# A change to a kernel

A Trainium2 kernel in raw Bass. Each change is traced through the code before it is run; then its result is given, and at the end why.

## The inputs

From the reference program:

~~~python
kernel_name = 'mk_gps_d1_gnn_r8_a2d5f0'
~~~

The reference program's inputs, by name, type and shape:

~~~text
x: float32 [1250, 512]
src: int32 [20000]
dst: int32 [20000]
L0_gnn_W1: float32 [512, 512]
L0_gnn_b1: float32 [512]
L0_gnn_W2: float32 [512, 512]
L0_gnn_b2: float32 [512]
L0_mix_Wq: float32 [512, 512]
L0_mix_Wk: float32 [512, 512]
L0_mix_Wv: float32 [512, 512]
L0_mix_W1: float32 [512, 512]
L0_mix_W2: float32 [512, 512]
L0_ffn_gate_weight: float32 [1, 512, 8]
L0_ffn_experts: float32 [8, 512, 512]
~~~

## The kernel

This version passes the check below. Parts that the changes do not touch are left out, as marked.

~~~python
from contextlib import ExitStack
import numpy as np
import concourse.bass as bass
from concourse import mybir
ALU = mybir.AluOpType
ACT = mybir.ActivationFunctionType
F32 = mybir.dt.float32
F32R = mybir.dt.float32r
BF16 = mybir.dt.bfloat16
F16 = mybir.dt.float16
I32 = mybir.dt.int32
I16 = mybir.dt.int16
# ... lines 13 to 15 left out
N, D, E = 1250, 512, 20000
NE, TOPK = 8, 1250 // 8
TT = 125
NT = N // TT
C = D // 128
ET = 125
NE_T = E // ET
W = 17
# ... lines 24 to 32 left out
WARM, WARMER = 12, 8
CHUNKS = [(0, 416), (416, 832), (832, N)]
PARTS = [(0, 1), (1, 2), (2, 3), (3, 5), (5, 8), (8, NT)]
ON_ACT = (4, 6, 7, 9)
ON_DVE = (0, 1, 2, 3, 5, 8)
LN_EPS, CLIP_EPS, SINKHORN = 1e-5, 1e-6, 8
SLOT = 128
REST = 32
# ... lines 41 to 46 stand in the diff
WAYS = 2 ** RADIX
LANES = WAYS - 1
HALF = NT // 2
MASKED = [(0, 6), (6, NT)]
TP = NE_T // 2
EARLY = 2
CUTS = (slice(0, 112), slice(112, TT))
KB = 1024
def psum_plan():
    uses, filled, readers, turn = {}, [0] * 8, [[] for _ in range(8)], {}
    def use(name, banks, *read_by):
        k = turn.get(banks, 0)
        turn[banks] = k + 1
        b = banks[k % len(banks)]
        uses[name] = (b, filled[b] + 1, readers[b])
        filled[b] += 1
        readers[b] = list(read_by)
    low, high = (0, 1, 2, 3), (4, 5, 6, 7)
    def turned(i):
        if i < NT:
# ... lines 67 to 72 stand in the diff
    for c in range(C):
        use(f"mp{c}", (4, 5, 6), ("mph_ready", c + 1), ("mpl_ready", c + 1))
        if c == 0:
            use("kmt", (7,), ("diag_ready", 1))
        if c == 1:
            use("kmb", (7,), ("k_shift", NT))
# ... lines 79 to 101 left out
    for ch in range(3):
        for f in range(C):
            n = ch * C + f + 1
            use(f"z{ch}_{f}", (low, high, low)[ch], ("zh_ready", n), ("zl_ready", n))
    for i in range(NT):
        use(f"h2_{i}", high, ("h2h_ready", i + 1), ("h2l_ready", i + 1))
    for i in range(NT + 1):
        if i < NT:
# ... lines 110 to 116 stand in the diff
        use(f"sink{r}", (3, 0), ("p_ready", r + 2) if r + 1 < SINKHORN else ("ind_ready", 1))
    for r in range(len(SHIFTS)):
        use(f"rad{r}", (1, 2), ("count_read", r + 1))
    use("rank", (4,), ("tie_ready", 1))
    use("order", (5,), ("place_ready", 1))
    use("slots", (6,), ("idx_ready", 1))
    use("gates", (7,), ("gate_ready", 1))
    for j, c in enumerate(COLUMNS):
# ... lines 125 to 132 stand in the diff
    column, n = {}, 0
    for s in range(VISITS[0]):
        column[0, s] = n
# ... lines 136 to 172 left out
def gps_block(nc, x_in, src_t, dst_t, rows_in, gW1T, gb1, gW2T, gb2, WqT, WkT, Wv, mW1, mW2T,
              gate_w, experts, out):
    plan = psum_plan()
    scratch = nc.dram_tensor("scratch", [N, 2 * D], F32).ap()
    with ExitStack() as ctx:
        base = nc.sbuf_base + (-nc.sbuf_base) % 32
        def at(name, shape, dt, off):
            return nc.alloc_sbuf_tensor_at(name, shape, dt, offset=base + int(off * KB))
        areas = {"a": [197 * KB, int(207.8 * KB)], "p": [125 * KB, 135 * KB], "k": [120 * KB, 125 * KB],
                 "c": [int(161.5 * KB), 173 * KB], "m": [int(189.5 * KB), 197 * KB]}
        def small(name, shape, dt, area):
            size = int(np.prod(shape[1:])) * mybir.dt.size(dt)
            off = areas[area][0]
            areas[area][0] += size + (-size) % 32
            assert areas[area][0] <= areas[area][1], (name, areas[area])
            return at(name, shape, dt, off / KB)
# ... lines 189 to 198 left out
        K = at("K", [128, NT, D], F32, 0)
# ... lines 200 to 223 left out
        AC = at("AC", [128, 2, N - CHUNKS[2][0]], F32R, 192.75)
        Y = at("Y", [128, NT, D], F32, 137.25)
        YT = at("YT", [128, 2, C, TT + 3], F32, 157.5)
        YX = at("YX", [128, RING, 2, D], F32, 137.25)
        FTH, FTL = pair("FT", [128, 2, C, SLOT], 125, 4)
        FTR = at("FTR", [128, C, SLOT], F32, 133)
        FO = at("FO", [128, 4, D], F32, 100)
# ... lines 231 to 237 stand in the diff
        below = small("below", [128, NB], F32, "k")
        EDGE = at("EDGE", [128, 2, NE_T], I32, 121)
        KEYS = at("KEYS", [128, 2, NE_T], F32, 117)
# ... lines 241 to 244 left out
        ESUM = small("ESUM", [128, D], F32, "p")
        ident = small("ident", [128, 128], F32, "a")
        ones = small("ones", [128, 128], F32, "a")
        tri = small("tri", [128, 128], F32, "a")
        iota = small("iota", [128, 128], F16, "a")
        places = small("places", [128, HOTW], F16, "a")
# ... lines 251 to 256 stand in the diff
        RING_S = at("RING_S", [128, RING_B, 128], BF16, 125)
        RING_D = at("RING_D", [128, RING_B, W * NT], BF16, 129)
        start = small("start", [128, NB + 1], F32, "a")
# ... lines 260 to 266 left out
        rstd = small("rstd", [128, 4, NT], F32, "a")
        away = small("away", [128, NT], F32, "a")
        rmax = small("rmax", [128, NT], F32, "a")
        rsum = small("rsum", [128, 2, NT], F32, "a")
# ... lines 271 to 279 stand in the diff
        tri16 = small("tri16", [128, 128], BF16, "c")
        lane = small("lane", [128, LANES], I32, "c")
        ctab = small("ctab", [128, len(SHIFTS), LANES], I32, "c")
# ... lines 283 to 286 left out
        before = small("before", [128, NE, NT + 1], BF16, "c")
# ... lines 288 to 303 left out
        gate = small("gate", [128, 3, NT], BF16, "c")
        gres = small("gres", [128, 2, NT], F32, "c")
        gh = small("gh", [128, 3, NT], BF16, "c")
        tokv = small("tokv", [128, 3, NC], F32, "c")
# ... lines 308 to 312 left out
        PLACE = small("PLACE", [128, NC, NT], F16, "m")
        GATE = small("GATE", [128, 3, NC, NT], BF16, "m")
        PS = [ctx.enter_context(nc.psum_tensor(f"ps{b}", [128, 512], F32)) for b in range(8)]
        def view(name, chunks=C):
            return PS[plan[name][0]].rearrange("p (c t) -> p c t", c=chunks)
        full = [sem(f"bank_full{b}") for b in range(8)]
# ... lines 319 to 325 stand in the diff
            "k_stored kmax_step diag_ready rmax_ready q_exp q_ready k_shift k_exp eh_ready el_ready "
            "esum_step krs_ready e_used vph_ready vpl_ready th_ready tl_ready cph_ready "
            "cpl_ready zero_ready keys_ready again_chain marked visited adj_hi q_inv qth_ready qtl_ready mix_added flag_in "
# ... lines 329 to 335 stand in the diff
        again_used = [sem(f"again_used{s}") for s in range(AGAIN)]
        splits = {"wk": (RAW_K, WKH, WKL), "w2": (RAW_2, W2H, W2L), "w1": (RAW_A, W1H, W1L),
                  "wv": (RAW_A, WVH, WVL), "wq": (RAW_A, WQH, WQL), "g1": (RAW_A, G1H, G1L),
                  "g2": (RAW_G2, G2H, G2L)}
# ... lines 340 to 352 left out
        def reads(eng, name):
            eng.wait_ge(full[plan[name][0]], plan[name][1])
# ... lines 355 to 364 left out
        def counts_of(g):
            lo, hi = group(g)
            return PS[4 + g % 2][0:TT, 0:NT * (hi - lo)].rearrange("p (d k) -> p k d", k=NT)
        def column(j):
            return slice(COLUMNS[j], COLUMNS[j] + 1)
        block = ctx.enter_context(nc.Block())
        @block.sync
        def _(sp):
            def rows(w):
                return w.rearrange("(c p) f -> p c f", p=128)
            def tiles(a, i, n=1):
                return a[TT * i:TT * (i + n), :].rearrange("(i p) f -> p i f", p=TT)
            def load_x(part):
                lo, hi = PARTS[part]
                for p in CUTS:
                    sp.dma_start(X[p, lo:hi, :], tiles(x_in, lo, hi - lo)[p]).then_inc(ld_x[part], 16)
            def load_wk(c):
                sp.dma_start(RAW_K[:, c, :], WkT[128 * c:128 * (c + 1), :]).then_inc(ld_wk[c], 16)
            def load_weight(name, w):
                sp.dma_start(splits[name][0][:], rows(w)).then_inc(loads[name], 16)
            load_x(0)
# ... lines 386 to 391 stand in the diff
                load_x(part)
            sp.dma_start(ROWS[0:TP], rows_in).then_inc(loads["edges"], 16)
            load_weight("w2", mW2T)
            load_weight("w1", mW1)
            for last, name, w in (("w1", "wv", Wv), ("wv", "wq", WqT), ("wq", "g1", gW1T)):
                sp.wait_ge(*hi_of(last, C - 1))
                for c in range(C):
                    sp.wait_ge(*lo_of(last, c))
                load_weight(name, w)
                if name == "wq":
                    sp.wait_ge(done["esum_step"], NT)
                    sp.wait_ge(done["eh_ready"], NT)
                    sp.wait_ge(done["el_ready"], NT)
                    for p in CUTS:
                        sp.dma_start(X[p], tiles(x_in, 0, NT)[p]).then_inc(loads["x_again"], 16)
            sp.wait_ge(done["cpl_ready"], C)
            sp.dma_start(bias[0][0:TT, :], gb1.rearrange("(a f) -> a f", a=1).broadcast_to([TT, D])).then_inc(loads["b1"], 16)
            sp.wait_ge(done["mix_added"], NT)
            load_weight("g2", gW2T)
            sp.dma_start(EDGE[0:ET, 0, :], src_t).then_inc(loads["pairs"], 16)
            sp.dma_start(EDGE[0:ET, 1, :], dst_t).then_inc(loads["pairs"], 16)
            sp.dma_start(bias[1][0:TT, :], gb2.rearrange("(a f) -> a f", a=1).broadcast_to([TT, D])).then_inc(loads["b2"], 16)
            def store_x(i):
                sp.wait_ge(done["x_final"], i + 1)
                for p in CUTS:
                    sp.dma_start(tiles(out, i)[p], X[p, i:i + 1, :]).then_inc(done["st_out"], 16)
                    sp.dma_start(tiles(scratch, i)[p, :, D:2 * D], X[p, i:i + 1, :]).then_inc(done["st_scratch"], 16)
            def store_y(i):
                sp.wait_ge(done["y_ready"], i + 1)
                for p in CUTS:
                    sp.dma_start(tiles(scratch, i)[p, :, 0:D], Y[p, i:i + 1, :]).then_inc(done["st_scratch"], 16)
            def load_expert(e):
                sp.dma_start(RAW_E[e][:], rows(experts[e])).then_inc(loads[f"exp{e}"], 16)
            reads(sp, f"h2_{NT - 1}")
            sp.wait_ge(done["h2_biased"], NT)
            sp.wait_ge(done["zl_ready"], 3 * C)
            sp.dma_start(gw[:], rows(gate_w[0])).then_inc(loads["gate"], 16)
# ... lines 429 to 433 left out
            reads(sp, f"o{NT - 1}")
            for e in range(EARLY, NE - 1):
                load_expert(e)
# ... lines 437 to 446 stand in the diff
        def _(pool):
            count = [0]
            def link(ins):
                count[0] += 1
                ins.then_inc(done["pool_chain"], 1)
                pool.wait_ge(done["pool_chain"], count[0])
            link(nc.gpsimd.memset(ones[:], 1.0))
# ... lines 454 to 463 left out
            def split_lo(name, c):
                raw, hi, lo = splits[name]
                pool.wait_ge(*hi_of(name, c))
                nc.gpsimd.tensor_tensor(lo[:, c, :], raw[:, c, :], hi[:, c, :].bitcast(F32),
                                        ALU.subtract).then_inc(done["w_lo_pool"], 1)
            def rest_of_x(i):
                pool.wait_ge(done["xnh_ready"], i + 1)
                nc.gpsimd.tensor_tensor(XNL[0:TT, i, :], XF[0:TT, i, :], XNH[0:TT, i, :].bitcast(F32),
                                        ALU.subtract).then_inc(done["xnl_ready"], 1)
# ... lines 473 to 488 left out
            for s in range(VISITS[1]):
                n = sum(s < x for x in VISITS[1:])
                o = COLUMN[1, s]
                ins = nc.gpsimd.iota(first[:, o:o + n], [[W * NT, n]], base=W * NT, channel_multiplier=0,
# ... lines 493 to 495 left out
            ins.then_inc(done["ranges"], 1)
# ... lines 497 to 510 left out
            pool.wait_ge(done["st_scratch"], 2 * 16 * len(CUTS) * NT)
            pool.wait_ge(done["from_ready"], 1)
            def gather(j):
                nc.gpsimd.indirect_dma_start(
                    out=YX[0:SLOT, j % RING].rearrange("p a f -> p (a f)"), out_offset=None, in_=scratch,
                    in_offset=bass.IndirectOffsetOnAxis(ap=idx[0:SLOT, 0, column(j)].bitcast(U32), axis=0)).then_inc(gathered[j % RING], 16)
            for j in range(RING):
                gather(j)
            pool.wait_ge(done["st_out"], 16 * len(CUTS) * NT)
            for j in range(NC):
                pool.wait_ge(done["fo_ready"], j + 1)
# ... lines 522 to 528 left out
        def _(pe):
            def opens(name):
                for what, value in plan[name][2]:
                    pe.wait_ge(done[what], value)
                return PS[plan[name][0]]
            def closes(name, ins):
                ins.then_inc(full[plan[name][0]], 1)
            def visits(unit, n):
                for v in VISITS_AT.get((unit, n), ()):
# ... lines 538 to 546 left out
                    pe.matmul(PS[4 + g % 2][0:TT, o:o + width(b)], hot_s(v)[:, 0:TT], hot_d(v, width(b)), start=(s == 0),
                              stop=(s == VISITS[b] - 1), skip_group_check=True).then_inc(done["visited"], 1)
            def terms(ps, stationary, moving, first=True, last=True, between=None, at=1, before=None, unit=None, base=0):
                pairs = [(a, b, c) for c in range(C) for a, b in ((0, 0), (0, 1), (1, 0))]
# ... lines 551 to 565 left out
            def rows_of(t):
                return lambda c: t[:, c, :]
# ... lines 568 to 570 left out
            def warm(n):
                for _ in range(n):
                    pe.matmul(PS[plan["k0"][0]][:, 0:500], HOT_D[:, 0:128], HOT_D[:, 500:1000], start=True, stop=True)
            warm(WARM)
            pe.wait_ge(done["consts"], 1)
            def turn_x(i):
                pe.wait_ge(*xf_of(i))
                opens(f"xt{i}")
                ps = view(f"xt{i}")
                for c in range(C):
                    mm = pe.transpose(ps[:, c, 0:TT], XF[0:TT, i, 128 * c:128 * (c + 1)], ident[0:TT, 0:TT])
                closes(f"xt{i}", mm)
# ... lines 583 to 589 stand in the diff
                kw = dict(between=lambda: turn_x(inside[0]), at=inside[1]) if inside else {}
                tile_product(f"k{i}", i, WKH, WKL, before=wk_ready if i == 0 else None, **kw)
                if i >= 2 and i != 3 and i + 2 < NT:
                    turn_x(i + 2)
            def peak_rows():
                pe.wait_ge(done["diag_ready"], 1)
                closes("kmb", pe.matmul(opens("kmb")[0:TT, :], ones[:, 0:TT], diag[:].rearrange("p c f -> p (c f)"),
# ... lines 597 to 600 left out
            for c in range(C):
# ... lines 602 to 605 left out
                product(f"mp{c}", ps[:], (block_of(W1H, c), block_of(W1L, c)), (rows_of(W2H), rows_of(W2L)), before=add_one,
                        between=peak_rows if c == 1 else None, at=8)
# ... lines 608 to 613 left out
            def tile_ranks():
                pe.wait_ge(done["touched"], 1)
                ps = opens("ranks")[0:TP, 0:2 * NB].rearrange("p (h b) -> p h b", h=2)
                for h in range(2):
                    pe.matmul(ps, tri[0:TP, 0:TP], touch[0:TP, h:h + 1, :].broadcast_to([TP, 2, NB]), start=(h == 0), stop=False,
                              skip_group_check=True)
                closes("ranks", pe.matmul(ps[:, 1, :], ident[0:TP, 0:TP], touch[0:TP, 0, :], start=False, stop=True,
                                          skip_group_check=True))
# ... lines 622 to 699 left out
            def count_again():
# ... lines 701 to 704 left out
                def tiles_again(g, n, opening):
                    for a in range(AGAIN):
                        pe.wait_ge(again[a], g * rounds + n + 1)
                        pe.matmul(ps[:, 0:HOTW], HOT_S[0:ET, a, 0:TT], HOT_D[0:ET, HOTW * a:HOTW * (a + 1)],
                                  start=(opening and a == 0), stop=False, skip_group_check=True).then_inc(again_used[a], 1)
                with pe.Fori(0, NG) as g:
# ... lines 711 to 714 left out
                    pe.matmul(ps[:, 0:2], zero[0:1, 0:TT], zero[0:1, 0:2], start=False, stop=True,
                              skip_group_check=True).then_inc(done["again_full"], 1)
# ... lines 717 to 749 left out
            pe.wait_ge(*lo_of("g2", C - 1))
# ... lines 751 to 754 left out
            def turn_y(i):
                pe.wait_ge(done["y_ready"], i + 1)
                opens(f"yt{i}")
                for c in range(C):
                    mm = pe.transpose(view(f"yt{i}")[:, c, 0:TT], Y[0:TT, i, 128 * c:128 * (c + 1)], ident[0:TT, 0:TT])
                closes(f"yt{i}", mm)
            def turn_last():
                i = NT - 1
                pe.wait_ge(done["x_final"], NT)
                opens(f"yt{i}")
# ... lines 765 to 776 stand in the diff
                for c in range(C):
                    mm = pe.matmul(ps, YT[:, i % 2, c, 0:TT], gw[:, c, :], start=(c == 0), stop=(c == C - 1))
                if i == NT - 1:
                    closes("last", mm)
                elif i == NT - 2:
                    closes("logits", mm)
                else:
                    mm.then_inc(done["yt_used"], 1)
            def collect(i):
# ... lines 786 to 795 stand in the diff
                        pe.matmul(ps, AT[0:TT, k, t], h[0:TT, k, :], start=(k == 0 and n == 0), stop=False)
                if i == 0:
                    pe.wait_ge(done["h2l_ready"], NT)
# ... lines 799 to 804 left out
                with pe.Else():
                    pe.nop()
                pe.matmul(ps, AT[0:TT, NT - 1, t], H2H[0:TT, NT - 1, :], start=False, stop=False)
                closes(f"o{i}", pe.matmul(ps, AT[0:TT, NT - 1, t], H2L[0:TT, NT - 1, :], start=False, stop=True))
            def keep_clock(n, bank):
                for _ in range(n):
# ... lines 811 to 835 stand in the diff
                for h, (lo, hi) in enumerate(MASKED):
                    pe.wait_ge(done["ind_ready"], 2 * r + h + 1)
                    for i in range(lo, hi):
                        mm = pe.matmul(ps[0:TT, 0:NE * LANES], ones16[0:TT, 0:TT], MASK[0:TT, i].rearrange("p e c -> p (e c)"),
                                       start=(i == 0), stop=(i == NT - 1))
                closes(f"rad{r}", mm)
# ... lines 842 to 864 left out
            keep_clock(11, plan["fo1"][0])
            def turn_slot(j):
                pe.wait_ge(gathered[j % RING], 16 * (j // RING + 1))
                opens(f"ft{j}")
                for c in range(C):
                    mm = pe.transpose(view(f"ft{j}")[:, c, 0:SLOT], YX[0:SLOT, j % RING, 0, 128 * c:128 * (c + 1)], ident[0:SLOT, 0:SLOT])
# ... lines 871 to 901 stand in the diff
                return nc.scalar.activation(o, i, ACT.Copy, **kw)
            def split_hi(name, c):
                if name == "wk":
                    act.wait_ge(ld_wk[c], 16)
                else:
                    act.wait_ge(loads[name], 16)
                copy(splits[name][1][:, c, :], splits[name][0][:, c, :]).then_inc(done["w_hi"], 1)
            def ps_of(name):
                return PS[plan[name][0]]
            def root(p):
                w = slice(*PARTS[p])
                act.wait_ge(done["var_ready"], p + 1)
                nc.scalar.activation(rstd[0:TT, 1, w], mv[0:TT, w, 1], ACT.Abs_reciprocal_sqrt, bias=eps[0:TT, 0:1]).then_inc(done["sqrt_ready"], 1)
            def round_x(i):
                act.wait_ge(*xf_of(i))
                copy(XNH[0:TT, i, :], XF[0:TT, i, :]).then_inc(done["xnh_ready"], 1)
            def turned_x(i):
                reads(act, f"xt{i}")
                copy(XTH[:, i, :, 0:TT], view(f"xt{i}")[:, :, 0:TT]).then_inc(done["xth_ready"], 1)
            act.wait_ge(done["eps_ready"], 1)
            nc.scalar.activation(eps[0:TT, 1:2], eps[0:TT, 0:1], ACT.Abs_reciprocal_sqrt)
            def normalise_on_act(i):
                part = next(p for p, (lo, hi) in enumerate(PARTS) if lo <= i < hi)
                act.wait_ge(done["inv_ready"], part + 1)
                nc.scalar.activation(XF[0:TT, i, :], X[0:TT, i, :], ACT.Identity, bias=away[0:TT, i:i + 1],
                                     scale=rstd[0:TT, 2, i:i + 1]).then_inc(done["xf_act"], 1)
            def store_k(i):
                reads(act, f"k{i}")
                copy(K[0:TT, i, :], ps_of(f"k{i}")[0:TT, :]).then_inc(done["k_stored"], 1)
# ... lines 931 to 1002 left out
            for c in range(C):
                reads(act, f"tt{c}")
                copy(TH[:, c, :], ps_of(f"tt{c}")[:]).then_inc(done["th_ready"], 1)
# ... lines 1006 to 1012 left out
            def store_counts(g, v):
                assert g == stored[0]
                stored[0] += 1
                lo, hi = group(g)
                act.wait_ge(done["visited"], v + 1)
                nc.scalar.activation(AT[0:TT, :, lo:hi], counts_of(g), ACT.Copy).then_inc(done["adj_hi"], 1)
            for c in range(C):
                groups_ending(f"vp{c}")
                reads(act, f"vp{c}")
                copy(VPH[:, c, :], ps_of(f"vp{c}")[:]).then_inc(done["vph_ready"], 1)
                split_hi("wq", c)
            def round_q(i):
# ... lines 1025 to 1027 left out
                copy(QTH[:, i % 2, :, 0:TT], view(f"qt{i}")[:, :, 0:TT]).then_inc(done["qth_ready"], 1)
            act.wait_ge(done["krs_ready"], 1)
            for c in range(C):
                groups_ending(f"cp{c}")
                reads(act, f"cp{c}")
                copy(CPH[:, c, :], ps_of(f"cp{c}")[:], scale=krs[:, 1, c:c + 1]).then_inc(done["cph_ready"], 1)
            for i in range(NT):
# ... lines 1035 to 1045 left out
                copy(Q[0:TT, i % 3, :], Q[0:TT, i % 3, :], scale=rsum[0:TT, 1, i:i + 1]).then_inc(done["q_ready"], 1)
# ... lines 1047 to 1053 left out
            for i in range(NT):
                act.wait_ge(done["h1_biased"], i + 1)
                copy(H1H[0:TT, i, :], ps_of(f"h{i}")[0:TT, :]).then_inc(done["h1h_ready"], 1)
# ... lines 1057 to 1059 left out
            for ch, (c0, c1) in enumerate(CHUNKS):
                for f in range(C):
                    reads(act, f"z{ch}_{f}")
                    nc.scalar.activation(ZH[:, f, c0:c1], ps_of(f"z{ch}_{f}")[:, 0:c1 - c0], ACT.Relu).then_inc(done["zh_ready"], 1)
            for i in range(NT):
                act.wait_ge(done["h2_biased"], i + 1)
                copy(H2H[0:TT, i, :], ps_of(f"h2_{i}")[0:TT, :]).then_inc(done["h2h_ready"], 1)
            def copy_yt(i):
                reads(act, f"yt{i}")
                if i >= 2:
                    act.wait_ge(done["yt_used"], i - 1)
                copy(YT[:, i % 2, :, 0:TT], view(f"yt{i}")[:, :, 0:TT]).then_inc(done["yt_ready"], 1)
            def split_expert(e):
                act.wait_ge(loads[f"exp{e}"], 16)
                copy(WEH[e][:], RAW_E[e][:]).then_inc(done["exp_hi"], 1)
# ... lines 1075 to 1085 stand in the diff
            for j, e in enumerate(COLUMNS):
                reads(act, f"ft{j}")
# ... lines 1088 to 1094 stand in the diff
                    copy(FTH[:, e % 2], view(f"ft{j}")).then_inc(done["fth_ready"], 1)
        @block.vector
        def _(dve):
            V = nc.vector
            count = [0]
            def link(ins):
                count[0] += 1
                ins.then_inc(done["dve_chain"], 1)
                dve.wait_ge(done["dve_chain"], count[0])
            def after(name, value):
                dve.wait_ge(done[name], value)
            def ps_of(name):
                return PS[plan[name][0]]
            t = slice(0, TT)
            def inverse_root(i, signal):
# ... lines 1110 to 1112 left out
                V.tensor_scalar(r, v, 1.5, g, ALU.add, ALU.mult).then_inc(done[signal], 1)
            def inverse_roots(w, signal):
# ... lines 1115 to 1118 left out
                V.scalar_tensor_tensor(away[t, w], mv[t, w, 0], -1.0, r, ALU.mult, ALU.mult).then_inc(done[signal], 1)
            def statistics(i):
                for p, (lo, _) in enumerate(PARTS):
                    if lo == i:
                        dve.wait_ge(ld_x[p], 16 * len(CUTS))
                return V.bn_stats(stat[0:TT, i, :], X[0:TT, i, :])
            def moments(p, ins):
                link(ins)
                for i in range(*PARTS[p]):
                    ins = V.bn_aggr(mv[0:TT, i, :], stat[0:TT, i, :])
                ins.then_inc(done["var_ready"], 1)
            def normalise(p):
# ... lines 1131 to 1136 left out
                for i in range(*PARTS[p]):
                    if i in ON_DVE:
                        V.tensor_scalar(XF[0:TT, i, :], X[0:TT, i, :], mv[0:TT, i, 0:1], rstd[0:TT, 2, i:i + 1],
                                        ALU.subtract, ALU.mult).then_inc(done["xf_dve"], 1)
            def x_left(i):
                after("xth_ready", i + 1)
                V.tensor_tensor(XTL[:, i, :, 0:TT], view(f"xt{i}")[:, :, 0:TT], XTH[:, i, :, 0:TT].bitcast(F32),
                                ALU.subtract).then_inc(done["xtl_ready"], 1)
            def split_lo(name, c):
                raw, hi, lo = splits[name]
                dve.wait_ge(*hi_of(name, c))
                V.tensor_tensor(lo[:, c, :], raw[:, c, :], hi[:, c, :].bitcast(F32), ALU.subtract).then_inc(done["w_lo_dve"], 1)
# ... lines 1149 to 1159 left out
            def edges_of_tiles():
                dve.wait_ge(loads["edges"], 16)
# ... lines 1162 to 1164 left out
            normalise(0)
            split_lo("wk", 0)
            moments(1, statistics(1))
# ... lines 1168 to 1173 stand in the diff
            statistics(3)
            moments(3, statistics(4))
            x_left(2)
# ... lines 1177 to 1210 left out
            def row_keys():
                src, dst = ROWS[0:TP, 0], ROWS[0:TP, 1]
                a, part = edge[0:TP, 0], edge[0:TP, 1]
                edge_keys(src, dst, a, part, keys[0:TP, 0], a)
                link(V.tensor_scalar(keys[0:TP, 1], a, 1.0, None, ALU.add))
                V.scalar_tensor_tensor(keys[0:TP, 2], a, 1.0, keys[0:TP, 1], ALU.add, ALU.subtract).then_inc(done["keys_ready"], 1)
# ... lines 1217 to 1237 left out
            def tiles_left():
                link(V.tensor_tensor(left[0:TP], left[0:TP], touch[0:TP], ALU.mult))
                V.tensor_reduce(over[0:TP, 0:1], left[0:TP].rearrange("p h b -> p (h b)"), AX, ALU.add).then_inc(done["flag_in"], 1)
            def chosen_keys():
                reads(dve, "keys")
                V.tensor_tensor(PLACES[0:ET, :], ps_of("keys")[0:ET, 0:NV], first[0:ET, :], ALU.subtract).then_inc(done["place_key"], 1)
# ... lines 1244 to 1254 left out
            def add_exp(i):
                after("k_exp", i + 1)
                if i == 0:
                    ins = V.tensor_copy(ESUM[0:TT, :], K[0:TT, 0, :])
                else:
                    after("esum_step", i)
                    ins = V.tensor_tensor(ESUM[0:TT, :], ESUM[0:TT, :], K[0:TT, i, :], ALU.add)
# ... lines 1262 to 1264 left out
            for c in range(C):
                ins = V.tensor_scalar(diag[:, c, :], ident[:], kmt[:, c:c + 1], None, ALU.mult)
# ... lines 1267 to 1387 left out
            def h2_left(i):
                after("h2h_ready", i + 1)
                V.tensor_tensor(H2L[0:TT, i, :], ps_of(f"h2_{i}")[0:TT, :], H2H[0:TT, i, :].bitcast(F32), ALU.subtract).then_inc(done["h2l_ready"], 1)
            dve.wait_ge(loads["b1"], 16)
# ... lines 1392 to 1399 left out
            dve.wait_ge(loads["pairs"], 32)
            after("flag_ready", 1)
            large = dve.value_load(flag[0:1, 0:1], min_val=0, max_val=1)
            def count_again():
                home, place = KEYS[0:ET, 0, :], KEYS[0:ET, 1, :]
                steps = [0]
                def link_again(ins):
                    steps[0] += 1
                    ins.then_inc(done["again_chain"], 1)
# ... lines 1409 to 1412 left out
                def tiles_again(g, n):
                    lo, hi = group(g)
                    w = HOTW
                    for a in range(AGAIN):
# ... lines 1417 to 1420 left out
                        V.tensor_scalar(HOT_S[0:ET, a, :], iota[0:ET, :], home[:, bass.ds(col, 1)], None, ALU.is_equal).then_inc(again[a], 1)
                for g in range(NG):
                    lo, hi = group(g)
# ... lines 1424 to 1429 left out
                    V.tensor_tensor(AL[0:TT, :, d], ps, AT[0:TT, :, d].bitcast(F32), ALU.subtract).then_inc(done["again_go"], 1)
# ... lines 1431 to 1444 left out
            for ch, (c0, c1) in enumerate(CHUNKS):
                residual(ch * NT, c0, c1)
                for f in range(C):
                    after("zh_ready", ch * C + f + 1)
                    V.scalar_tensor_tensor(ZL[:, f, c0:c1], ps_of(f"z{ch}_{f}")[:, 0:c1 - c0], 0.0, ZH[:, f, c0:c1].bitcast(F32),
                                           ALU.max, ALU.subtract).then_inc(done["zl_ready"], 1)
            dve.wait_ge(loads["b2"], 16)
# ... lines 1452 to 1456 left out
            def expert_left(e, n):
                after("exp_hi", e + 1)
                half = slice(C // 2 * n, C // 2 * (n + 1))
                ins = V.tensor_tensor(WEL[e][:, half, :], RAW_E[e][:, half, :], WEH[e][:, half, :].bitcast(F32),
# ... lines 1461 to 1466 stand in the diff
            def radix_tables():
                after("rconsts", 1)
                for r, s in enumerate(SHIFTS):
# ... lines 1470 to 1473 left out
            for i in range(NT):
                residual((3 + i) * NT, TT * i, TT * (i + 1))
                reads(dve, f"o{i}")
                V.scalar_tensor_tensor(X[0:TT, i, :], ps_of(f"o{i}")[0:TT, :], 0.0, X[0:TT, i, :], ALU.max, ALU.add).then_inc(done["x_final"], 1)
# ... lines 1478 to 1504 stand in the diff
                    normal_row(NT - 1)
                reads(dve, f"sink{r}")
                link(V.reciprocal(s8[t, 1, :], ps_of(f"sink{r}")[t, 0:NE]))
                link(V.tensor_tensor(P8[t], P8[t], s8[t, 1:2, :].broadcast_to([TT, NT, NE]), ALU.mult))
                link(V.tensor_reduce(s10[t, 0, :], P8[t], AX, ALU.add))
# ... lines 1510 to 1553 left out
            V.tensor_tensor(w8[t], ps_of("order")[t, 0:NE * NT].rearrange("p (e i) -> p e i", e=NE), fin,
                            ALU.mult).then_inc(done["place_ready"], 1)
# ... lines 1556 to 1571 left out
            V.tensor_scalar(idx[u, 0, :], ps, -1.0, 0.0, ALU.add, ALU.max).then_inc(done["from_ready"], 1)
            link(V.tensor_scalar(tokv[u, 2, :], ps, 0.0, 8192.0, ALU.is_equal, ALU.mult))
            V.scalar_tensor_tensor(idx[u, 1, :], ps, -1.0, tokv[u, 2, :], ALU.add, ALU.add).then_inc(done["idx_ready"], 1)
# ... lines 1575 to 1585 left out
            for n in range(3):
                ins = V.tensor_tensor(GATE[t, n, 0:NE], fin, gh[t, n:n + 1, :].broadcast_to([TT, NE, NT]), ALU.mult)
            ins.then_inc(done["gate_in"], 1)
            reads(dve, "gates")
            V.tensor_reduce(tokv[u, 1, :], ps_of("gates")[u, 0:3 * NC].rearrange("p (n c) -> p c n", n=3), AX,
                            ALU.add).then_inc(done["gate_ready"], 1)
            after("gate_ready", 1)
            after("idx_ready", 1)
            def weigh(j):
                reads(dve, f"fo{j}")
                if COLUMNS[j] >= NE:
                    after("rest_ready", 4 * (NC - COLUMNS[j]))
# ... lines 1598 to 1617 stand in the diff
def kernel(**inputs):
    import numpy as _np
    import concourse.bacc as _bacc
# ... lines 1621 to 1647 left out
~~~

## The check

Each version is built for the chip and then run in the instruction-level simulator with its race detector on. The run must end, and the outputs must be finite and agree with the reference within bounds. A version can fail by a data race, a semaphore race, a deadlock, NaN or inf, wrong values, a read of memory that it has not written, or a refusal by the build. The simulator fills memory that was never written with NaN and refuses most reads of bytes that still belong to an earlier tile. The race detector takes semaphore waits and drains, with what follows from them, as order. Queue order serves between TensorE's matmuls and transposes, except in the row-tile case below; on another engine it does not order a compute instruction's write after an earlier compute instruction's read, whatever the distance. It also counts as data races, when nothing orders them, two engines on one PSUM bank and 32-partition quadrant, reads included; two matmuls from different row tiles of one tiling mode into one bank and quadrant; and two Pool instructions in which different Q7 cores both read or both write the same 16 partitions, the cores being counted from each operand's start partition. A wait on an engine's compute instruction covers its earlier compute instructions. Most reads of SBUF or PSUM bytes last written under another tensor's name are refused, padding included.

## Change 1, to the kernel above

~~~diff
--- before.py
+++ after.py
@@ -41,6 +41,7 @@
 GROUPS = NE // 4
 NC = NE + GROUPS
 COLUMNS = [NE + 1, *range(NE), NE]
+LEFT_ORDER = [1, 0, *range(2, NE)]
 RING = 6
 RADIX = 3
 SHIFTS = list(range(27, -1, -RADIX))
@@ -67,6 +68,7 @@
             use(f"xt{i}", high, ("xth_ready", i + 1), ("xtl_ready", i + 1))
     turned(0)
     turned(1)
+    use("gsums", (3,), ("gsum_ready", 1))
     for i in range(NT):
         use(f"k{i}", low, ("k_stored", i + 1), ("kmax_step", i + 1))
         turned(i + 2)
@@ -110,7 +112,6 @@
             use(f"o{i}", low, ("x_final", i + 1))
         if i:
             use(f"yt{i - 1}", (4, 5, 6), ("yt_ready", i))
-    use("gsums", (7,), ("gsum_ready", 1))
     use("logits", (7,), ("p_ready", 1))
     use("last", (2,), ("p_ready", 1))
     for r in range(SINKHORN):
@@ -125,8 +126,9 @@
         if c < NE:
             use(f"ft{j}", (0, 1), ("fth_ready", c + 1), ("ftl_ready", c + 1))
         else:
-            use(f"ft{j}", (0, 1), ("ftr_ready", NC - c))
+            use(f"ft{j}", (0, 1), ("ftr_half", NC - c), ("ftr_ready", NC - c))
         use(f"fo{j}", (2, 3), ("fo_ready", j + 1))
+    use("foot", (0,), ("fo_ready", NC))
     return uses
 def block_columns():
     edges = [min(W * b, N) for b in range(NB + 1)]
@@ -231,7 +233,7 @@
         experts_at = [pair(f"WE{e}", [128, C, D], o) for e, o in enumerate((109, 173, 20, 36, 52, 68, 84, 0))]
         WEH, WEL = [p[0] for p in experts_at], [p[1] for p in experts_at]
         RAW_E = [at(f"RAW_E{e}", [128, C, D], F32, o + 8) for e, o in enumerate((109, 173, 20, 36, 52, 68, 84, 0))]
-        RAW_AGAIN = [at(f"RAW_AGAIN{e}", [128, C, D], F32, o) for e, o in enumerate((109, 117, 173, 181))]
+        RAW_AGAIN = [at(f"RAW_AGAIN{e}", [128, C, D], F32, o) for e, o in ((1, 109), (2, 173), (3, 181))]
         KMAX = small("KMAX", [128, D], F32, "k")
         ROWS = small("ROWS", [128, 2, 2, ET], I32, "k")
         touch = small("touch", [128, 2, NB], F32, "k")
@@ -251,6 +253,8 @@
         HOME = small("HOME", [128, NV], F32, "a")
         PLACES = small("PLACES", [128, NV], F32, "a")
         keys = at("keys", [128, 3, 2, ET], F16, areas["a"][0] / KB)
+        LEFT_0 = [at("LEFT_0a", [128, 2, D], F32R, 16), at("LEFT_0b", [128, 1, D], F32R, 135),
+                  at("LEFT_0c", [128, 1, D], F32R, areas["a"][0] / KB)]
         HOT_S = small("HOT_S", [128, RING_A, 128], BF16, "a")
         edge = at("edge", [128, 2, 2, ET], F32, areas["a"][0] / KB)
         HOT_D = small("HOT_D", [128, RING_A * W * NT], BF16, "a")
@@ -271,9 +275,11 @@
         kmt = small("kmt", [128, C], F32, "a")
         krs = small("krs", [128, 2, C], F32, "a")
         flag = small("flag", [128, 1], I32, "a")
+        gw1 = small("gw1", [128, C, NE], F32, "a")
+        gate_sum = small("gate_sum", [128, NE], F32, "a")
         gw = small("gw", [128, C, NE], F32, "c")
         P8 = small("P8", [128, NT, NE], F32, "c")
-        gsum = small("gsum", [128, 3, NE], F32, "c")
+        last8 = small("last8", [128, 2, NE], F32, "c")
         s8 = small("s8", [128, 2, NE], F32, "c")
         s10 = small("s10", [128, 2, NT], F32, "c")
         ones16 = small("ones16", [128, 128], BF16, "c")
@@ -319,7 +325,7 @@
         ld_x = [sem(f"ld_x{p}") for p in range(len(PARTS))]
         ld_wk = [sem(f"ld_wk{c}") for c in range(C)]
         loads = {n: sem(f"ld_{n}") for n in ("edges", "w1", "w2", "wq", "wv", "b1", "b2", "g1",
-                                             "g2", "gate", "pairs", "x_again", *(f"again{g}" for g in range(4)), *(f"exp{e}" for e in range(NE)))}
+                                             "g2", "gate", "gate1", "pairs", "x_again", *(f"again{g}" for g in range(1, 4)), *(f"exp{e}" for e in range(NE)))}
         done = {n: sem(n) for n in (
             "consts rconsts ranges eps_ready w_hi w_lo_dve w_lo_pool exp_hi el_split dve_chain pool_chain var_ready sqrt_ready inv_ready xf_act xf_dve xnh_ready "
             "xnl_ready xth_ready xtl_ready grp_ready touched sel_ready home_ready place_key mph_ready mpl_ready "
@@ -329,7 +335,7 @@
             "flag_ready again_full again_go zh_ready zl_ready ac_ready ac_used h1_biased h1h_ready h1l_ready h2_biased h2h_ready h2l_ready "
             "x_final var2_ready sqrt2_ready inv2_ready y_ready yt_ready yt_used p_ready ind_ready "
             "gsum_ready from_ready count_read rank_in tie_ready order_in place_ready route_ready idx_ready gate_in gate_ready st_scratch "
-            "st_out ftr_ready fth_ready ftl_ready rest_ready fo_ready").split()}
+            "st_out ftr_ready ftr_half fth_ready ftl_ready rest_ready rest_half fo_ready").split()}
         gathered = [sem(f"gathered{r}") for r in range(RING)]
         scattered = [sem(f"scattered{s}") for s in range(4)]
         again = [sem(f"again{s}") for s in range(AGAIN)]
@@ -386,6 +392,7 @@
             load_wk(0)
             load_wk(1)
             load_x(1)
+            sp.dma_start(gw1[:], rows(gate_w[0])).then_inc(loads["gate1"], 16)
             load_wk(2)
             load_wk(3)
             for part in range(2, len(PARTS)):
@@ -437,10 +444,9 @@
             sp.wait_ge(done["st_out"], 16 * len(CUTS) * NT)
             sp.wait_ge(done["st_scratch"], 2 * 16 * len(CUTS) * NT)
             load_expert(NE - 1)
-            for g in range(4):
-                if g % 2 == 0:
-                    reads(sp, f"fo{1 + g // 2}")
-                sp.dma_start(RAW_AGAIN[g][:], rows(experts[g])).then_inc(loads[f"again{g}"], 16)
+            for g in range(1, 4):
+                reads(sp, f"fo{1 if g == 1 else 2}")
+                sp.dma_start(RAW_AGAIN[g - 1][:], rows(experts[g])).then_inc(loads[f"again{g}"], 16)
             for s in range(4):
                 sp.wait_ge(scattered[s], 16 * len(range(s, NC, 4)))
         @block.gpsimd
@@ -583,7 +589,12 @@
             def wk_ready(c):
                 pe.wait_ge(*lo_of("wk", c))
             turn_x(0)
-            warm(WARMER)
+            pe.wait_ge(loads["gate1"], 16)
+            ps = opens("gsums")
+            for c in range(C):
+                mm = pe.matmul(ps[0:TT, 0:NE], ones[:, 0:TT], gw1[:, c, :], start=(c == 0), stop=(c == C - 1))
+            closes("gsums", mm)
+            warm(WARMER - 4)
             for i in range(NT):
                 pe.wait_ge(done["xtl_ready"], i + 1)
                 inside = {0: (1, 4), 1: (2, 4), 2: (3, 5), 4: (5, 3)}.get(i)
@@ -765,12 +776,6 @@
                 for c in range(C):
                     mm = pe.transpose(view(f"yt{i}")[:, c, 0:TT], X[0:TT, i, 128 * c:128 * (c + 1)], ident[0:TT, 0:TT])
                 closes(f"yt{i}", mm)
-            def gate_sums():
-                pe.wait_ge(loads["gate"], 16)
-                ps = opens("gsums")
-                for c in range(C):
-                    mm = pe.matmul(ps[0:TT, 0:NE], ones[:, 0:TT], gw[:, c, :], start=(c == 0), stop=(c == C - 1))
-                closes("gsums", mm)
             def logits(i):
                 pe.wait_ge(done["yt_ready"], i + 1)
                 ps = opens("last")[0:TT, 0:NE] if i == NT - 1 else PS[plan["logits"][0]][0:TT, NE * i:NE * (i + 1)]
@@ -786,10 +791,6 @@
                 ps = opens(f"o{i}")[0:TT, :]
                 t = slice(TT * i, TT * (i + 1))
                 for k in range(NT - 1):
-                    if i == NT - 1 and k == 4:
-                        logits(NT - 3)
-                    if i == NT - 1 and k == NT - 2:
-                        turn_y(NT - 2)
                     if i == 0:
                         pe.wait_ge(done["h2l_ready"], k + 1)
                     for n, h in enumerate((H2H, H2L)):
@@ -811,25 +812,23 @@
                     pe.matmul(PS[bank][:], WEH[0][:, 0, 0:128], WEH[0][:, 0, :], start=True, stop=True)
             for i in range(NT):
                 collect(i)
-                if 1 <= i < NT - 1:
+                if i:
                     turn_y(i - 1)
-                if i == 1:
-                    gate_sums()
                 if i == 2:
                     opens("logits")
-                if 2 <= i < NT - 1:
+                    pe.wait_ge(loads["gate"], 16)
+                if i >= 2:
                     logits(i - 2)
+            turn_last()
             logits(NT - 2)
-            turn_last()
+            logits(NT - 1)
             pe.wait_ge(done["exp_hi"], 1)
-            keep_clock(2, plan[f"o{NT - 3}"][0])
-            logits(NT - 1)
-            keep_clock(2, plan[f"o{NT - 3}"][0])
+            keep_clock(3, plan[f"o{NT - 3}"][0])
             for r in range(SINKHORN):
                 pe.wait_ge(done["p_ready"], r + 1)
                 closes(f"sink{r}", pe.matmul(opens(f"sink{r}")[0:TT, 0:NE], ones[0:TT, 0:TT], s8[0:TT, 0, :],
                                              start=True, stop=True))
-                keep_clock(4 if r + 1 < SINKHORN else 8, plan["order"][0])
+                keep_clock(6 if r + 1 < SINKHORN else 8, plan["order"][0])
             pe.wait_ge(done["rconsts"], 1)
             for r in range(len(SHIFTS)):
                 ps = opens(f"rad{r}")
@@ -871,31 +870,41 @@
                 closes(f"ft{j}", mm)
             def expert(j, between):
                 e = COLUMNS[j]
-                pe.wait_ge(done["el_split"], e + 1)
+                pe.wait_ge(done["el_split"], LEFT_ORDER.index(e) + 1)
                 pe.wait_ge(done["ftl_ready"], e + 1)
                 product(f"fo{j}", opens(f"fo{j}")[0:SLOT, :],
-                        (lambda c: FTH[:, e % 2, c, :], lambda c: FTL[:, e % 2, c, :]), (rows_of(WEH[e]), rows_of(WEL[e])),
+                        (lambda c: FTH[:, e % 2, c, :], lambda c: FTL[:, e % 2, c, :]), (rows_of(WEH[e]), left_of(e)),
                         between=between, at=3)
-            def rests(j, raw):
-                pe.wait_ge(done["ftr_ready"], NC - COLUMNS[j])
-                ps = opens(f"fo{j}")
-                for c in range(C):
-                    for q in range(4):
-                        p = slice(REST * q, REST * (q + 1))
-                        mm = pe.matmul(ps[p, :], FTR[:, c, p], raw[q][:, c, :], start=(c == 0), stop=(c == C - 1), skip_group_check=True)
-                        if c == C - 1:
-                            mm.then_inc(done["rest_ready"], 1)
-                closes(f"fo{j}", pe.nop())
+            def left_of(e):
+                if e:
+                    return rows_of(WEL[e])
+                return lambda c: LEFT_0[max(c - 1, 0)][:, c if c < 2 else 0, :]
+            def rests(j, raw, between=None):
+                pe.wait_ge(done["ftr_half"], NC - COLUMNS[j])
+                parts = [(f"fo{j}", 0, D)] if between is not None else [(f"fo{j}", 0, D // 2), ("foot", D // 2, D)]
+                for name, lo, hi in parts:
+                    ps = opens(name)
+                    for c in range(C):
+                        if c == 2:
+                            pe.wait_ge(done["ftr_ready"], NC - COLUMNS[j])
+                            if between is not None:
+                                between()
+                        for q in range(4):
+                            p = slice(REST * q, REST * (q + 1))
+                            mm = pe.matmul(ps[p, 0:hi - lo], FTR[:, c, p], raw[q][:, c, lo:hi], start=(c == 0), stop=(c == C - 1),
+                                           skip_group_check=True)
+                            if c == C - 1:
+                                mm.then_inc(done["rest_ready"], 1)
+                    closes(name, pe.nop())
             turn_slot(0)
-            turn_slot(1)
             for e in range(4, NE):
                 pe.wait_ge(loads[f"exp{e}"], 16)
-            rests(0, RAW_E[4:NE])
+            rests(0, RAW_E[4:NE], lambda: turn_slot(1))
             for j in range(1, NC - 1):
                 expert(j, lambda: turn_slot(j + 1))
-            for g in range(4):
+            for g in range(1, 4):
                 pe.wait_ge(loads[f"again{g}"], 16)
-            rests(NC - 1, RAW_AGAIN)
+            rests(NC - 1, [RAW_E[0], *RAW_AGAIN])
         @block.scalar
         def _(act):
             def copy(o, i, **kw):
@@ -1075,11 +1084,14 @@
             for i in range(NT + 1):
                 if 4 <= i < 4 + EARLY:
                     split_expert(i - 4)
+                if i == NT - 1:
+                    copy_yt(i - 1)
+                    copy_yt(i)
                 if i < NT:
                     act.wait_ge(done["var2_ready"], i + 1)
                     nc.scalar.activation(rstd[0:TT, 1, i:i + 1], mv[0:TT, i, 1:2], ACT.Abs_reciprocal_sqrt,
                                          bias=eps[0:TT, 0:1]).then_inc(done["sqrt2_ready"], 1)
-                if i:
+                if 0 < i < NT - 1:
                     copy_yt(i - 1)
             for e in range(EARLY, NE):
                 split_expert(e)
@@ -1088,7 +1100,7 @@
                 if e >= NE:
                     if j:
                         act.wait_ge(done["rest_ready"], 4)
-                    copy(FTR[:], view(f"ft{j}")).then_inc(done["ftr_ready"], 1)
+                    copy(FTR[:, 0:2], view(f"ft{j}")[:, 0:2]).then_inc(done["ftr_half"], 1)
                 else:
                     if e >= 2:
                         reads(act, f"fo{j - 2}")
@@ -1168,6 +1180,8 @@
             x_left(0)
             normalise(1)
             split_lo("wk", 3)
+            reads(dve, "gsums")
+            V.tensor_copy(gate_sum[t], ps_of("gsums")[t, 0:NE]).then_inc(done["gsum_ready"], 1)
             moments(2, statistics(2))
             x_left(1)
             normalise(2)
@@ -1461,6 +1475,12 @@
                                       ALU.subtract)
                 if n == 1:
                     ins.then_inc(done["el_split"], 1)
+            def first_left():
+                dve.wait_ge(done["st_out"], 16 * len(CUTS) * NT)
+                dve.wait_ge(done["st_scratch"], 2 * 16 * len(CUTS) * NT)
+                for o, part in zip(LEFT_0, (slice(0, 2), slice(2, 3), slice(3, 4))):
+                    ins = V.tensor_tensor(o[:], RAW_E[0][:, part, :], WEH[0][:, part, :].bitcast(F32), ALU.subtract)
+                ins.then_inc(done["el_split"], 1)
             def normal_row(i):
                 V.tensor_scalar(Y[0:TT, i, :], X[0:TT, i, :], mv[0:TT, i, 0:1], rstd[0:TT, 2, i:i + 1],
                                 ALU.subtract, ALU.mult).then_inc(done["y_ready"], 1)
@@ -1478,27 +1498,23 @@
                 after("x_final", i + 1)
                 link(V.bn_stats(stat[0:TT, i, :], X[0:TT, i, :]))
                 V.bn_aggr(mv[0:TT, i, :], stat[0:TT, i, :]).then_inc(done["var2_ready"], 1)
-                if i == NT - 1:
-                    reads(dve, "logits")
-                    V.tensor_scalar(P8[t, 0:i, :], ps_of("logits")[t, 0:i * NE].rearrange("p (i e) -> p i e", e=NE), CLIP_EPS, None, ALU.max)
                 after("sqrt2_ready", i + 1)
                 inverse_root(i, "inv2_ready")
                 after("inv2_ready", i + 1)
                 if i < NT - 1:
                     normal_row(i)
-                if 4 <= i < 4 + 2 * EARLY:
-                    expert_left((i - 4) // 2, (i - 4) % 2)
-                if i == 1:
-                    reads(dve, "gsums")
-                    V.tensor_copy(gsum[t, 0, :], ps_of("gsums")[t, 0:NE]).then_inc(done["gsum_ready"], 1)
-                if i == 3:
+                if i in (5, 6):
+                    expert_left(1, i - 5)
+                if i == 7:
                     radix_tables()
             i = NT - 1
             link(V.scalar_tensor_tensor(away[t, i:i + 1], mv[t, i, 0:1], -1.0, rstd[t, 2, i:i + 1], ALU.mult, ALU.mult))
-            link(V.tensor_scalar(gsum[t, 1, :], gsum[t, 0, :], away[t, i:i + 1], None, ALU.mult))
+            link(V.tensor_scalar(last8[t, 0, :], gate_sum[t], away[t, i:i + 1], None, ALU.mult))
+            reads(dve, "logits")
+            V.tensor_scalar(P8[t, 0:i, :], ps_of("logits")[t, 0:i * NE].rearrange("p (i e) -> p i e", e=NE), CLIP_EPS, None, ALU.max)
             reads(dve, "last")
-            link(V.scalar_tensor_tensor(gsum[t, 2, :], ps_of("last")[t, 0:NE], rstd[t, 2, i:i + 1], gsum[t, 1, :], ALU.mult, ALU.add))
-            link(V.tensor_scalar(P8[t, i, :], gsum[t, 2, :], CLIP_EPS, None, ALU.max))
+            link(V.scalar_tensor_tensor(last8[t, 1, :], ps_of("last")[t, 0:NE], rstd[t, 2, i:i + 1], last8[t, 0, :], ALU.mult, ALU.add))
+            link(V.tensor_scalar(P8[t, i, :], last8[t, 1, :], CLIP_EPS, None, ALU.max))
             for r in range(SINKHORN):
                 V.tensor_reduce(s8[t, 0, :], P8[t].rearrange("p i e -> p e i"), AX, ALU.add).then_inc(done["p_ready"], 1)
                 if r == 0:
@@ -1598,20 +1614,34 @@
                 dve.wait_ge(gathered[j % RING], 16 * (j // RING + 1))
                 if j >= 4:
                     dve.wait_ge(scattered[j % 4], 16 * (j // 4))
-                V.scalar_tensor_tensor(FO[u, j % 4, :], ps_of(f"fo{j}")[u, :], tokv[u, 1, column(j)], YX[u, j % RING, 1, :],
-                                       ALU.mult, ALU.add).then_inc(done["fo_ready"], 1)
-            lefts = [(e, n) for e in range(EARLY, NE) for n in range(2)]
-            for e, n in lefts[0:2]:
-                expert_left(e, n)
+                for name, lo, hi in ([(f"fo{j}", 0, D)] if j + 1 < NC else [(f"fo{j}", 0, D // 2), ("foot", D // 2, D)]):
+                    if lo:
+                        reads(dve, name)
+                        after("rest_ready", 12)
+                    ins = V.scalar_tensor_tensor(FO[u, j % 4, lo:hi], ps_of(name)[u, 0:hi - lo], tokv[u, 1, column(j)],
+                                                 YX[u, j % RING, 1, lo:hi], ALU.mult, ALU.add)
+                ins.then_inc(done["fo_ready"], 1)
+            lefts = [(e, n) for e in range(2, NE) for n in range(2)]
+            def rest_rows(j):
+                reads(dve, f"ft{j}")
+                if j:
+                    after("rest_ready", 4)
+                V.tensor_copy(FTR[:, 2:C], view(f"ft{j}")[:, 2:C]).then_inc(done["ftr_ready"], 1)
+            first_left()
+            rest_rows(0)
+            for k in lefts[0:2]:
+                expert_left(*k)
             for j, e in enumerate(COLUMNS):
+                if j == NC - 1:
+                    rest_rows(j)
                 if e < NE:
                     after("fth_ready", e + 1)
                     V.tensor_tensor(FTL[:, e % 2], view(f"ft{j}"), FTH[:, e % 2].bitcast(F32), ALU.subtract).then_inc(done["ftl_ready"], 1)
-                for k in {0: lefts[2:4], 1: lefts[5:6], 3: lefts[8:9]}.get(e, ()):
+                for k in {0: lefts[2:3], 1: lefts[4:5], 3: lefts[7:8], 5: lefts[10:11]}.get(e, ()):
                     expert_left(*k)
                 if j:
                     weigh(j - 1)
-                for k in {0: lefts[4:5], 1: lefts[6:7], 2: lefts[7:8], 3: lefts[9:10], 4: lefts[10:11], 5: lefts[11:12]}.get(e, ()):
+                for k in {0: lefts[3:4], 1: lefts[5:6], 2: lefts[6:7], 3: lefts[8:9], 4: lefts[9:10], 5: lefts[11:12]}.get(e, ()):
                     expert_left(*k)
             weigh(NC - 1)
 _OUT = ((N, D), "float32")
~~~

### Trace

1. Hunks in order.
- `LEFT_ORDER = [1, 0, 2..7]`: order of `el_split` increments.
- `gsums` moves from bank 7 to bank 3, ahead of `k0`.
- `ft0` and `ft9` get readers `ftr_half` and `ftr_ready`; new use `foot` in bank 0.
- `RAW_AGAIN` becomes three tensors at 109, 173, 181 KiB.
- New `LEFT_0a` (16 KiB), `LEFT_0b` (135 KiB), `LEFT_0c` (start of `HOT_S`).
- New `gw1`, `gate_sum` in area "a"; `gsum` becomes `last8`.
- Semaphores: `gate1`, `ftr_half`, `rest_half` added, `again0` dropped.
- SP: early load of `gw1`; three reloads behind `fo1`, `fo2`, `fo2`.
- PE: gate sums early; `gate_sums` removed; `turn_y`, `logits`, `turn_last` and `keep_clock` reordered; `expert` reads `left_of`; `rests` split by chunk and column half.
- ACT: `copy_yt(8)`, `copy_yt(9)` before the last root; copies only `FTR[:, 0:2]`.
- DVE: early copy to `gate_sum`; `first_left`; `logits` read moved; `weigh` split; `rest_rows` copies `FTR[:, 2:C]`; `lefts` reindexed.

2. Early gate sums. PE waits `loads["gate1"], 16` and has waited `consts`; the line that increments `consts` after `ones` is left out. The four fp32 matmuls write bank 3, columns 0:8. `warm` writes `plan["k0"][0]`, bank 0, since `(3,)` keeps its own turn count. DVE does `reads(dve, "gsums")`, value 1 of `full[3]`. Does `k3` overwrite bank 3 under that read? Its readers entry is now `("gsum_ready", 1)`, which `opens` waits on, and the DVE copy depends on no `k` tile. Closed by that entry.

3. Space. Area "a" grows by 128 + 32 bytes; several of its sizes are left out, so the total cannot be formed. Area "c" shrinks by 32 bytes. `LEFT_0a` takes 16 to 20 KiB, between `WE7` (0 to 16) and `WE2` (from 20). `LEFT_0b` takes 135 to 137, between `FTR` (133 to 135) and `YX` (137.25). `LEFT_0c` is 2 KiB from the start of `HOT_S`; `RING_A` is left out. All three are written by `first_left` under their own names before PE reads them.

4. Tail of the `o` loop. PE: `collect(9)`, `turn_y(8)`, `logits(7)`, `turn_last`, `logits(8)`, `logits(9)`. ACT at i = 8: root 8, `copy_yt(7)`; at i = 9: `copy_yt(8)`, `copy_yt(9)`, root 9. Is there a cycle? `turn_y(8)` needs `y_ready` 9, which needs only root 8. `copy_yt(8)` waits `yt_used` 7, given by `logits(6)`, the last reader of `YT` slot 0. `copy_yt(9)` waits `yt_used` 8, given by `logits(7)`, which reads slot 1, and `yt9` needs `x_final` 10, which DVE posts before `after("sqrt2_ready", 10)`. No cycle forms and both slots are free when rewritten. The `gate` wait that left with `gate_sums` returns at i = 2, before `logits(0)`. DVE reads bank 7 behind `reads(dve, "logits")`, closed by `logits(8)`.

5. `el_split`. DVE increments: `expert_left(1, 1)` at i = 6 gives 1, `first_left` gives 2, expert 2 gives 3. PE waits `LEFT_ORDER.index(e) + 1`: 2 for e = 0, 1 for e = 1, 8 for e = 7, which matches. `first_left` reads `WEH[0]`, written by ACT; the earlier `after("exp_hi", 2)` covers that copy. `left_of(0)`: c = 0, 1 give `LEFT_0a[:, 0]`, `[:, 1]`; c = 2 gives `LEFT_0b`; c = 3 gives `LEFT_0c`, as written. The twelve `lefts` are issued as 0,1; 2,3 (e = 0); 4,5 (e = 1); 6 (e = 2); 7,8 (e = 3); 9 (e = 4); 10,11 (e = 5): each once, each before its expert is needed. Is `RAW_E[4]` overwritten by `WEL[4]` while `rests(0)` reads it? `lefts[4]` follows `fth_ready` 2, which follows `ft2`, turned after `rests(0)` on PE, so the order holds.

6. Reloads. `RAW_AGAIN[0]` at 109 covers `WEH[0]`, last read by `fo1`; SP waits `reads(sp, "fo1")`, and `first_left` precedes `fo1` through `el_split` 2. 173 and 181 cover `WEH[1]` and `WEL[1]`, behind `fo2`. `RAW_E[0]` at 117 to 125 is no longer split in place and stays raw for `rests(9)`. Nothing open here.

7. Counts in `rests`. j = 0 gives `rest_ready` 4; j = 9 gives 8 after `fo9` (bank 3) and 12 after `foot` (bank 0). `weigh(9)` waits 4·(10 − 8) = 8, then 12. `foot` opens on the readers of `ft8`, `fth_ready` 8 and `ftl_ready` 8. `turn_slot(1)` inside `rests(0)` writes bank 1 while the open group sits in bank 2, so its written-bits are untouched. PE reads `FTR[:, 0:2]` behind `ftr_half` and `FTR[:, 2:4]` behind `ftr_ready`. The counts agree.

8. The two readers of `ft0` and `ft9`. `ft0` is bank 0, `ft9` bank 1, each filled on 128 partitions.
ACT: `reads(act, f"ft{j}")`, for j = 9 also `rest_ready` 4, then `copy(FTR[:, 0:2], view(f"ft{j}")[:, 0:2])`.
DVE: `reads(dve, f"ft{j}")`, for j = 9 also `rest_ready` 4, then `V.tensor_copy(FTR[:, 2:C], view(f"ft{j}")[:, 2:C])`.
ACT reads columns 0:256 and DVE columns 256:512 of one bank, on all four quadrants. Does anything order the two? For ordinary slots DVE reads the bank behind `after("fth_ready", e + 1)`; `rest_rows` holds no wait on `ftr_half`, and the ACT branch holds none on `ftr_ready`.
Indirect order at j = 0: DVE's preceding waits are `gate_ready`, `idx_ready`, `st_out`, `st_scratch` and `full[0]`, none of which follows the ACT copy; the only printed waiters on `ftr_half` are on PE, in `rests` and in `opens` of the bank's next use. ACT's preceding waits are the `exp` loads and `full[0]`, none of which follows the DVE copy. The ACT branch for `e >= NE` is printed whole in the diff.
At j = 9: DVE's latest waits are `fth_ready` 8 and `fo7`, both earlier than the ACT copy of `ft9`, so this pair is unordered as well.
The Trainium skill, "PSUM — Partial Sum Buffer", states that a ScalarE read and a VectorE read of one bank and quadrant collide even at disjoint columns, and the check counts two engines on one bank and quadrant as a race, reads included. Both copies are released by the same `full[0]` value: an unordered bank conflict.

9. Weighing. Steps 2 and 4 to 7 close on printed waits; no deadlock or miscounted semaphore appears. A refusal for 160 bytes in area "a" or for two more semaphores cannot be shown from the printed lines. The conflict of step 8 rests on absent waits and exists on every schedule, first at `ft0` in bank 0 and again at `ft9` in bank 1. The forecast is that the build succeeds and the race detector reports the ACT and DVE reads of `ft0` as a data race.

Verdict before the run: it fails with a data race (chance of passing: 5 in 100).

### Result

The version failed with a data race.

~~~text
PsumBankConflict: PSUM bank conflict (core 0): Activation READ(ps0) and the earlier DVE READ(ps0) both use PSUM bank 0, partitions 0-31, and nothing orders them: the earlier instruction is DVE instruction #1085 and engine Activation is only synchronized with DVE instructions through #1080.
Prior Instruction I-8147 : DVE TensorCopy wait:S[bank_full0]>=21 out=[dt.float32@FTR_104_set+256:[[512, 128], [1, 256]]] in=[dt.float32@ps0_set+256:[[512, 128], [1, 256]]]  update:S[ftr_ready]++1
Current Instruction I-4881 : ACT Activation wait:S[bank_full0]>=21 out=[dt.float32@FTR_104_set:[[512, 128], [1, 256]]] in=[dt.float32@ps0_set:[[512, 128], [1, 256]], 0, 1, 0] func=ActivationFunctionType.Copy  update:S[ftr_half]++1
~~~

## Trying a fix

Step 8 found this: DVE #1085 and the ACT copy both wait only for `bank_full0` 21, and ACT knows DVE through #1080. `rest_rows` needs a wait on `ftr_half`: 1 for `ft0`, 2 for `ft9`; ACT never waits on this copy, so none circles.

~~~diff
--- before.py
+++ after.py
@@ -1627,4 +1627,5 @@
                 if j:
                     after("rest_ready", 4)
+                after("ftr_half", NC - COLUMNS[j])
                 V.tensor_copy(FTR[:, 2:C], view(f"ft{j}")[:, 2:C]).then_inc(done["ftr_ready"], 1)
             first_left()
~~~

The expression `NC - COLUMNS[j]` gives 1 and 2, so each DVE read follows ACT's read of the same bank. ACT reaches `ft0` after expert loads and `ft9` after `fo6`, neither behind this copy, so no deadlock should arise. The second `ftr_half` increment follows `rest_ready` 4, hence the first. The remaining risk is a fault after `ft0` that the conflict hid, in the reloads or `foot`; their printed counts agree. Chance of passing: 88 in 100.

The patched version passed the check.

The pass confirms that the `ftr_half` wait was enough; no run tested the `ft9` pair alone, and the patched version was not run on a chip. The patch cures the fault and gives up the overlap of the two copies. By the printed waits, an ACT wait on `ftr_ready` should also serve; it was not run. "ACT never waits on this copy" and "neither behind this copy" are too broad: ACT's `rest_ready` 4 before `ft9` follows DVE's `ft0` copy through PE; no cycle forms.

## Why change 1 failed

The rule comes from the check: two engines on one PSUM bank and quadrant must be ordered, reads included. The Trainium skill, "PSUM — Partial Sum Buffer", adds that colliding reads mostly return wrong data, which would be expected on a chip where the copies overlap (not run). Before the change ACT alone copied these slots into `FTR`; DVE's reads for `FTL` came behind `after("fth_ready", e + 1)`.

The trace in hindsight. Step 8 decided it, and holds for `ft0`. Its second pair, at `ft9`, was not reported; the patched version orders that pair as well. Its list of DVE's latest waits there leaves out the `gathered` and `scattered` waits of `weigh(7)`, which come after `fo7` and do not follow the ACT copy of `ft9` either. Step 2 rested on the left-out `consts` increment, step 3 on left-out area "a" sizes and `RING_A`, steps 2 and 5 partly on left-out bodies and waits, so step 9's "close on printed waits" is too broad. The runs show that the build accepted the 160 added bytes and the two extra semaphores; the patched version keeps the lines of steps 2 to 7, so the check raises nothing against them.

To carry over. When a change lets two engines access one PSUM bank and quadrant, as in an evacuation split between ScalarE and VectorE by columns, check that a wait, or a chain of waits, puts one access after the other; a shared wait on the matmul's semaphore does not order the two, and disjoint columns do not help within a bank and quadrant.
